# A change to a kernel

A Trainium2 kernel in raw Bass. Each change is traced through the code before it is run; then its result is given, and at the end why.

## The kernel

This version passes the check below. Parts that the changes do not touch are left out, as marked.

~~~python
import concourse.bass as bass
from concourse import mybir
from contextlib import ExitStack
import math
P = 128
N = 2500
E = 82500
F = 128
G = 100
L0 = 6
L1 = 3
TPG = 4
GE = TPG * P
S = 6
U = 18
Q = U // S
NG = -(-E // GE)
NIT = NG // U
assert NG % U == 0 and U % S == 0
EP = NG * GE
WIN = 32
KMAX = N // WIN + 1
CH = 512
NCH = -(-N // CH)
NP = NCH * CH
START_MAX = N
NCOL = N + WIN
NB = NP // P
# ... lines 29 to 34 stand in the diff
CUTOFF = 10.0
LN2 = math.log(2.0)
XCLAMP = 40.0
LN_EPS = 1e-5
EW_W1, EW_W2, EW_B1, EW_N = 0, F, 2 * F, 2 * F + 1
# ... lines 40 to 50 stand in the diff
        def psum(name, n):
            return [ctx.enter_context(nc.psum_tensor(f"{name}{i}", [P, 512], f32)) for i in range(n)]
        def sem(name):
            return ctx.enter_context(nc.semaphore(name))
        def slot_sems(name, n=S):
            return [sem(f"{name}{i}") for i in range(n)]
        hT = sb("hT", [P, NP])
        aggT = sb("aggT", [P, NP])
        ident = sb("ident", [P, P])
# ... lines 60 to 68 stand in the diff
        b2_rest = sb("b2_rest", [1, 2, F])
        b2_flat = sb("b2_flat", [1, 3, F], bf16)
        b2_parts = sb("b2_parts", [3, GE], bf16)
        node_w = sb("node_w", [P, NW_N])
        cb2_ln2 = sb("cb2_ln2", [P, 1])
# ... lines 74 to 77 left out
        base_f = sb("base_f", [P, NG])
        base_i = sb("base_i", [P, NG], i32)
        span_max = sb("span_max", [P, 1])
        span_i = sb("span_i", [P, 1], i32)
        span_s = sb("span_s", [P, 1], i32)
        passes = sb("passes", [P, 1], i32)
        counts = sb("counts", [P, NB + 1, NCOL], bf16)
        src_f = sb("src_f", [P, NG * TPG])
        scratch = counts[:, :, :].rearrange("p b n -> p (b n)").bitcast(f32)
# ... lines 87 to 92 stand in the diff
        ones_mat = sb("ones_mat", [P, P], bf16)
        rel_count = sb("rel_count", [P, BT])
# ... lines 95 to 98 left out
        attr = attr_buf[0:G]
        xT = attr_buf[:, 0:NCH, :].rearrange("p c n -> p (c n)")
        idx = sb("idx", [P, S, TPG], i32)
        rows = sb("rows", [P, S, GE])
        stage = rows[:, 0:NCH, :]
        rel_now = sb("rel_now", [P, U * TPG])
        cut_now = sb("cut_now", [P, U * TPG])
        win_now = sb("win_now", [P, WIN])
# ... lines 107 to 112 stand in the diff
        onehot = sb("onehot", [P, 2, HB * TPG, WIN])
        msg_flat = msg[:, :, :].rearrange("p b n -> p (b n)").bitcast(bf16)
        hi, mid, lo = parts = [src_hot[:, 0, :], src_hot[:, 1, :], msg_flat[:, 0:NP]]
        ps_h, ps_w, ps_a = (psum(name, 2) for name in ("ps_h", "ps_w", "ps_a"))
# ... lines 117 to 130 stand in the diff
                                                            ("mm2_", "msg_", "hot_", "agg_", "add_"))
        equal_done = slot_sems("equal_")
        exp_done = slot_sems("exp_")
        slices_set, win_set, count_slices = sem("slices_set"), sem("win_set"), sem("count_slices")
        tile_hot, tile_counted = slot_sems("tile_hot", TPG), slot_sems("tile_counted", TPG)
        count_added = sem("count_added")
        counts_ready = sem("counts_ready")
        hi_done, mid_done, lo_done, agg_sum, agg_in = (sem(s) for s in
            ("hi_done", "mid_done", "lo_done", "agg_sum", "agg_in"))
# ... lines 140 to 152 stand in the diff
        class Uses:
            def __init__(self, eng, n):
                self.eng, self.n, self.regs = eng, n, {}
            def value(self, u, scale=1, prime=1):
# ... lines 157 to 160 left out
            def wait(self, sems, u):
                self.eng.wait_ge(sems[u % S], self.value(u))
            def wait_count(self, sem, j):
                self.eng.wait_ge(sem, self.value(j * S))
            def wait_dma(self, sems, u, dmas=1):
                self.eng.wait_ge(sems[u % S], self.value(u, 16 * dmas, 0))
        def reached(c):
# ... lines 168 to 173 stand in the diff
        block = ctx.enter_context(nc.Block())
        @block.sync
        def _(sp):
# ... lines 177 to 184 stand in the diff
                    with sp.Fori(0, NIT) as it:
                        uses = Uses(sp, layer * (K * NIT) + k * NIT + it)
                        for u in range(U):
                            g = it * U + u
                            uses.wait(msg_done, u - S)
                            sp.dma_start(idx[:, u % S, :], src_d[bass.ds(g, 1)].rearrange("a p t -> (a p) t")
                                         ).then_inc(idx_in[u % S], 16)
                            if with_attr:
                                uses.wait(mm1_done, u - S)
# ... lines 194 to 215 stand in the diff
                sp.wait_ge(gin_w_free, g + 1)
                sp.dma_start(gin_w[:, :], gin_w_d[bass.ds(g, 1)].rearrange("a p t -> (a p) t")
                             ).then_inc(gin_w_in, 16)
                with sp.If(most > COUNT_MAX):
                    edge_loads(L0 + g, False)
# ... lines 221 to 239 stand in the diff
                        for u in range(U):
                            uses.wait_dma(idx_in, u)
                            uses.wait(msg_done, u - S)
# ... lines 243 to 257 stand in the diff
                pe.sem_inc(s, 1)
            def project(c, m, copied):
                pe.wait_ge(proj_copied, copied)
                for j in range(CH // P):
                    mm = pe.matmul(ps_t[c % 2][:, j * P:(j + 1) * P], hT[:, c * CH + j * P:c * CH + (j + 1) * P],
                                   m, start=True, stop=True)
                mm.then_inc(proj_done, 1)
# ... lines 265 to 269 left out
            K = load_passes(pe)
            def aggregate(uses, u, source):
                uses.wait(hot_done, u - u % HB)
                uses.wait(add_done, u - 2)
                for t in range(TPG):
                    mm = pe.matmul(ps_a[u % 2][:, 0:WIN], source[:, t * F:(t + 1) * F], onehot[:, u // HB % 2, u % HB * TPG + t, :],
                                   start=(t == 0), stop=(t == TPG - 1))
                mm.then_inc(agg_done[u % S], 1)
            def count_tile(uses, q):
# ... lines 279 to 282 left out
                for b in range(NB + 1):
                    src_side = src_hot[:, q % 2, b * P:(b + 1) * P] if b < NB else ones_mat[:, :]
                    mm = pe.matmul(ps_c[:, b * WIN:(b + 1) * WIN], src_side, dst_hot[:, j % 2, t, :],
# ... lines 286 to 295 stand in the diff
                                pe.wait_ge(b2_in, layer * (16 * TPG) + 16 * TPG)
                            if i < U:
                                uses.wait_dma(attr_in, i)
                                uses.wait(ssp_done, i - 2)
                                pe.matmul(ps_h[i % 2][:, :], edge_w[0:G, EW_W1:EW_W1 + F], attr[:, i % S, :],
                                          start=True, stop=True).then_inc(mm1_done[i % S], 1)
                            u = i - 2
                            if 0 <= u < U:
# ... lines 304 to 306 left out
                                for t in range(TPG):
                                    mm = pe.matmul(ps_w[u % 2][:, t * F:(t + 1) * F], hid[:, u % 3, t * P:(t + 1) * P],
                                                   edge_w[:, EW_W2:EW_W2 + F], start=False, stop=(t == TPG - 1))
                                mm.then_inc(mm2_done[u % S], 1)
                            u = i - 4
                            if u >= 0:
                                uses.wait(msg_done, u)
# ... lines 314 to 338 stand in the diff
                        pe.wait_ge(ln_sum, r * NCH + c + 1)
                        if c >= 2:
                            pe.wait_ge(ln_dev, r * NCH + c - 1)
                        pe.matmul(ps_h[c % 2][:, :], mean_mat[:, :], col(hT, c), start=True, stop=True
# ... lines 343 to 353 left out
            with pe.Fori(0, L1) as g:
# ... lines 355 to 365 left out
                with pe.Else():
                    for c in range(NCH):
                        for r, done in enumerate((hi_done, mid_done, lo_done)):
                            for b in range(NB):
# ... lines 370 to 376 left out
                                mm = pe.matmul(ps_t[c % 2][:, 0:reached(c)], parts[r][:, b * P:(b + 1) * P],
# ... lines 378 to 380 left out
                for c in range(NCH + 1):
# ... lines 382 to 387 left out
                    if c >= 1:
                        d = c - 1
                        pe.wait_ge(n_act, (g + L0) * NCH + d + 1)
                        if d >= 2:
                            pe.wait_ge(h_done, (g + L0) * NCH + d - 1)
                        pe.matmul(ps_w[d % 2][:, :], gin_w[:, GW_W2:GW_W2 + F], hid[:, d % 2, :],
                                  start=True, stop=True).then_inc(n_prod2, 1)
            layer_norm(1)
            for c in range(NCH):
                pe.wait_ge(ln_done, NCH + c + 1)
                project(c, ident[:, :], (L0 + L1 + 1) * NCH + c + 1)
# ... lines 399 to 442 stand in the diff
                        act.wait_ge(ln_dev, r * NCH + c + 1)
                        if c >= 2:
                            act.wait_ge(ln_var, r * NCH + c - 1)
                        act.activation(lg[:, c % 2, :], col(hT, c), ACT.Square).then_inc(ln_sq, 1)
                    if c >= 1:
# ... lines 448 to 451 left out
                        act.activation(ex[:, d % 2, :], ps_w[d % 2][:, :], ACT.Sqrt, bias=eps_col[:, :]
                                       ).then_inc(ln_std, 1)
            layer_norm(0)
            most = load_most_edges(act)
# ... lines 456 to 462 stand in the diff
                        if c < NCH:
                            act.wait_ge(proj_done, (g + (L0 + 1)) * NCH + c + 1)
                            act.copy(col(hi, c), ps_t[c % 2]).then_inc(hi_done, 1)
                        if c >= 1:
                            act.wait_ge(proj_copied, (g + (L0 + 1)) * NCH + c + 2)
                            act.copy(col(mid, c - 1), stage[:, c - 1, :]).then_inc(mid_done, 1)
                    act.wait_ge(agg_clear, g + (L0 + 1))
# ... lines 470 to 474 left out
                for c in range(NCH):
# ... lines 476 to 478 left out
                    act.activation(hid[:, c % 2, :], ps_h[c % 2][:, :], ACT.Relu,
                                   bias=gin_w[:, GW_B1:GW_B1 + 1]).then_inc(n_act, 1)
            layer_norm(1)
            for c in range(NCH):
                done = (L0 + L1 + 1) * NCH + c
# ... lines 484 to 487 left out
                act.dma_start(out_d[c * CH:c * CH + full * P, :].rearrange("(j p) f -> p j f", p=P),
                              stage[:, c, 0:full * F].rearrange("p (j f) -> p j f", f=F)).then_inc(out_done, 16)
# ... lines 490 to 493 left out
            act.wait_ge(out_done, 16 * (NCH + (1 if N % P else 0)))
        @block.vector
# ... lines 496 to 503 stand in the diff
            dve.wait_ge(pre, 1)
            grouped = dst_f[:, :].rearrange("p (g t) -> p g t", t=TPG)
            dve.tensor_reduce(base_f[:, :], grouped, AX.X, ALU.min)
# ... lines 507 to 512 stand in the diff
            dve.tensor_copy(src_f[:, :], src_i).then_inc(pre, 1)
            dve.wait_ge(ends_reduced, 1)
            dve.tensor_scalar(base_f[:, :], ends_all[:, 0, :], -1.0, None, ALU.mult).then_inc(pre, 1)
            dve.tensor_tensor(span, ends_all[:, 0, :], ends_all[:, 1, :], ALU.add).then_inc(pre, 1)
            dve.wait_ge(pre, 8)
            dve.tensor_reduce(span_max[:, :], span, AX.X, ALU.max).then_inc(pre, 1)
            dve.wait_ge(pre, 9)
            dve.tensor_copy(span_i[:, :], span_max[:, :]).then_inc(pre, 1)
            dve.wait_ge(pre, 10)
            dve.tensor_scalar(span_s[:, :], span_i[:, :], WIN.bit_length() - 1, None, ALU.arith_shift_right
                              ).then_inc(pre, 1)
            dve.wait_ge(pre, 11)
# ... lines 525 to 542 stand in the diff
                        t[:, first:first + tiles].unsqueeze(2).broadcast_to([P, tiles, WIN]))
            def match(u, signal):
                win, dst = windows_of(rel_now, u * TPG, HB * TPG)
                dve.tensor_tensor(onehot[:, u // HB % 2, :, :], win, dst, ALU.is_equal).then_inc(signal[u % S], 1)
# ... lines 547 to 566 left out
            def count_hot(uses, q):
                before = q - 2
                uses.wait_count(tile_counted[before % TPG], before // TPG)
                if q % TPG == 0:
                    win, dst = windows_of(rel_count, q, TPG)
# ... lines 572 to 574 left out
            def add_counts(uses, j, b):
# ... lines 576 to 579 left out
                dve.tensor_tensor(window, window, ps_c.rearrange("p (b w) -> p b w", w=WIN), ALU.add
                                  ).then_inc(count_added, 1)
            def iteration_slices(it, n):
# ... lines 583 to 589 stand in the diff
                    rest = b2_row[:, :] if r == 0 else b2_rest[:, r - 1, :]
                    dve.tensor_copy(b2_flat[:, r, :], rest).then_inc(b2_split, 1)
                    if r < 2:
# ... lines 593 to 600 stand in the diff
                        n = dve.snap(layer * (K * NIT) + k * NIT + it)
                        dve.wait_ge(win_set, (layer * K + k) * 2 + 2)
                        uses = Uses(dve, n)
# ... lines 604 to 609 stand in the diff
                                dve.tensor_scalar(xc[:, i % 2, :], ps_h[i % 2][:, :], edge_w[:, EW_B1:EW_B1 + 1],
                                                  XCLAMP, ALU.add, ALU.min).then_inc(clamp_done[i % S], 1)
                            u = i - 1
                            if 0 <= u < U:
                                uses.wait(log_done, u)
# ... lines 615 to 620 left out
                            if 0 <= u < U:
# ... lines 622 to 625 left out
                                dve.tensor_tensor(msg[:, u % 3, :], ps_w[u % 2][:, :], rows[:, u % S, :], ALU.mult
                                                  ).then_inc(msg_done[u % S], 1)
                                if u % HB == 0:
                                    weigh(uses, u)
                            if i in COUNT_STEP:
# ... lines 631 to 659 stand in the diff
                for c in range(NCH + 2):
                    if c < NCH:
# ... lines 662 to 664 left out
                    if c >= 2:
                        d = c - 2
                        dve.wait_ge(ln_std, r * NCH + d + 1)
                        dve.reciprocal(ex[:, d % 2, :], ex[:, d % 2, :]).then_inc(ln_inv, 1)
                        dve.wait_ge(ln_inv, r * NCH + d + 1)
                        dve.tensor_tensor(col(hT, d), col(hT, d), ex[:, d % 2, :], ALU.mult).then_inc(ln_done, 1)
                        if keep:
                            dve.wait_ge(ln_done, r * NCH + d + 1)
                            dve.tensor_copy(col(xT, d), col(hT, d)).then_inc(ln_keep, 1)
# ... lines 674 to 683 stand in the diff
            most = load_most_edges(dve)
            with dve.Fori(0, L1) as g:
                dve.wait_ge(gin_w_in, g * 16 + 16)
                dve.tensor_scalar(eps1[:, :], gin_w[:, GW_EPS:GW_EPS + 1], 1.0, None, ALU.add).then_inc(eps1_set, 1)
# ... lines 688 to 730 left out
def kernel(x, src, dst, edge_attr_100, edge_weight, L0_gnn_mlp_w1, L0_gnn_mlp_b1, L0_gnn_mlp_w2, L0_gnn_mlp_b2,
# ... lines 732 to 742 left out
    xT = np.ascontiguousarray(padded(arr(x), NP).T)
    src_g = np.ascontiguousarray(padded(arr(src), EP).reshape(NG, TPG, P).transpose(0, 2, 1))
    src_c = by_column(padded(arr(src), EP))
# ... lines 746 to 759 stand in the diff
    ident = np.eye(P, dtype=np.float32)
# ... lines 761 to 767 stand in the diff
        args.append(nc.dram_tensor(f"in_{name}", a.shape, mybir.dt.from_np(a.dtype), kind="ExternalInput").ap())
    out = nc.dram_tensor("out", (N, F), mybir.dt.float32, kind="ExternalOutput").ap()
    gnn_program(nc, *args, out)
    return run_bass_kernel_spmd(nc, [arrays], core_ids=[0]).results[0]["out"]
~~~

## The check

Each version is built for the chip and then run in the instruction-level simulator with its race detector on. The run must end, and the outputs must be finite and agree with the reference within bounds. A version can fail by a data race, a semaphore race, a deadlock, NaN or inf, wrong values, a read of memory that it has not written, or a refusal by the build. The simulator fills memory that was never written with NaN and refuses most reads of bytes that still belong to an earlier tile. The race detector takes semaphore waits and drains, with what follows from them, as order. Queue order serves between TensorE's matmuls and transposes, except in the row-tile case below; on another engine it does not order a compute instruction's write after an earlier compute instruction's read, whatever the distance. It also counts as data races, when nothing orders them, two engines on one PSUM bank and 32-partition quadrant, reads included; two matmuls from different row tiles of one tiling mode into one bank and quadrant; and two Pool instructions in which different Q7 cores both read or both write the same 16 partitions, the cores being counted from each operand's start partition. A wait on an engine's compute instruction covers its earlier compute instructions. Most reads of SBUF or PSUM bytes last written under another tensor's name are refused, padding included.

## Change 1, to the kernel above

~~~diff
--- before.py
+++ after.py
@@ -29,6 +29,8 @@
 HB = 2
 BG = NG // (L0 * NIT)
 BT = BG * TPG
+EARLY_AT = [(c + 1) * CH * NIT // N + 1 for c in range(NCH - 1)]
+assert len(set(EARLY_AT)) == NCH - 1 and EARLY_AT[-1] < NIT
 assert S % HB == 0 and U % HB == 0
 assert BG * L0 * NIT == NG and BG == Q
 COUNT_MAX = 255
@@ -40,11 +42,11 @@
 NW_CW2, NW_LIN, NW_NEXT, NW_CB2, NW_LB, NW_N = 0, F, 2 * F, 3 * F, 3 * F + 1, 3 * F + 2
 GW_W1, GW_W2, GW_B1, GW_B2, GW_EPS, GW_N = 0, F, 2 * F, 2 * F + 1, 2 * F + 2, 2 * F + 3
 COUNT_STEP = {1 + q + 2 * (q // TPG): q for q in range(BT)}
-def gnn_program(nc, xT_d, src_d, srcc_d, dst_d, ew_d, attr_d, edge_w_d, b2_d, first_w_d, node_w_d, gin_w_d, ident_d, iota_d, out_d):
+def gnn_program(nc, xT_d, src_d, srcc_d, dst_d, plan_d, ew_d, attr_d, edge_w_d, b2_d, first_w_d, node_w_d, gin_w_d, ident_d, iota_d, out_d):
     f32, i32, bf16, i16 = mybir.dt.float32, mybir.dt.int32, mybir.dt.bfloat16, mybir.dt.int16
     ACT, ALU, AX = mybir.ActivationFunctionType, mybir.AluOpType, mybir.AxisListType
     RMAX = bass.bass_isa.ReduceOp.max
-    table_d = nc.dram_tensor("node_table", [NP, F], f32, kind="Internal").ap()
+    table_d = [nc.dram_tensor(f"node_table{i}", [NP, F], f32, kind="Internal").ap() for i in range(2)]
     with ExitStack() as ctx:
         def sb(name, shape, dt=f32):
             return ctx.enter_context(nc.sbuf_tensor(name, shape, dt))
@@ -60,9 +62,13 @@
         mean_mat = sb("mean_mat", [P, P])
         ones3 = sb("ones3", [3, P], bf16)
         iota = sb("iota", [P, NP], i16)
-        half = sb("half", [P, 1])
+        half_col = sb("half_col", [P, 1])
         half_pi = sb("half_pi", [P, 1])
         eps_col = sb("eps_col", [P, 1])
+        plan = sb("plan", [P, NG + NIT])
+        early_now = sb("early_now", [P, NIT], i32)
+        slack = sb("slack", [P, 1])
+        sorted_dst = sb("sorted_dst", [P, 1])
         edge_w = sb("edge_w", [P, EW_N])
         b1_ln2 = sb("b1_ln2", [P, 1])
         b2_row = sb("b2_row", [1, F])
@@ -87,6 +93,10 @@
         dst_i, src_i, len_raw, len_mask = (scratch[:, i * NG * TPG:(i + 1) * NG * TPG] for i in range(4))
         dst_i, src_i = dst_i.bitcast(i32), src_i.bitcast(i32)
         ends, ends_all, span = (scratch[:, (4 * TPG + 2 * i) * NG:(4 * TPG + min(2 * i + 2, 5)) * NG] for i in range(3))
+        TABLES, ALL = (4 * TPG + 5) * NG, (NB + 1) * NCOL // 2
+        CLEAR_ACT = TABLES + 2 * NP
+        CLEAR_DVE = CLEAR_ACT + 5000
+        CLEAR_POOL = CLEAR_DVE + 4800
         ends, ends_all = (t.rearrange("p (a g) -> p a g", a=2) for t in (ends, ends_all))
         src_hot = sb("src_hot", [P, 2, NP], bf16)
         dst_hot = sb("dst_hot", [P, 2, TPG, WIN], bf16)
@@ -107,6 +117,7 @@
         xc = sb("xc", [P, 2, GE])
         first_w = xc[:, 1, 0:F]
         ex = sb("ex", [P, 2, GE])
+        stage_one = ex[:, 0, :]
         lg = sb("lg", [P, 2, GE])
         hid = sb("hid", [P, 3, GE])
         msg = sb("msg", [P, 3, GE])
@@ -117,14 +128,17 @@
         ps_pair = ctx.enter_context(nc.psum_tensor("ps_pair", [P, 1024], f32))
         ps_t = [ps_pair[:, 0:512], ps_pair[:, 512:1024]]
         ps_c = ps_pair[:, 0:(NB + 1) * WIN]
-        dst_in, first_in, consts_in, consts_set = sem("dst_in"), sem("first_in"), sem("consts_in"), sem("consts_set")
+        dst_in, first_in, plan_in, consts_in, consts_set = (sem(s) for s in
+            ("dst_in", "first_in", "plan_in", "consts_in", "consts_set"))
         pre = sem("pre")
         ends_reduced, cosine_done, ready = sem("ends_reduced"), sem("cosine_done"), sem("ready")
         edge_w_in, node_w_in, gin_w_in = sem("edge_w_in"), sem("node_w_in"), sem("gin_w_in")
         b2_split, b2_in = sem("b2_split"), sem("b2_in")
-        node_w_free, gin_w_free = sem("node_w_free"), sem("gin_w_free")
+        gin_w_free = sem("gin_w_free")
         b1_set, cb2_set, eps1_set = sem("b1_set"), sem("cb2_set"), sem("eps1_set")
-        table_in = slot_sems("table_in", NCH)
+        table_in = sem("table_in")
+        early_set, act_cleared, pool_cleared, dve_cleared = (sem(s) for s in
+            ("early_set", "act_cleared", "pool_cleared", "dve_cleared"))
         attr_in, idx_in, rows_in = slot_sems("attr_in"), slot_sems("idx_in"), slot_sems("rows_in")
         mm1_done, clamp_done, log_done, ssp_done = (slot_sems(s) for s in ("mm1_", "clamp_", "log_", "ssp_"))
         mm2_done, msg_done, hot_done, agg_done, add_done = (slot_sems(s) for s in
@@ -140,13 +154,13 @@
         proj_done, proj_copied = sem("proj_done"), sem("proj_copied")
         n_prod1, n_clamp, n_exp, n_act, n_ssp, n_prod2 = (sem(s) for s in
             ("n_prod1", "n_clamp", "n_exp", "n_act", "n_ssp", "n_prod2"))
-        x_in = sem("x_in")
+        x_in, h_kept = sem("x_in"), sem("h_kept")
         h_done, agg_clear, z_done = sem("h_done"), sem("agg_clear"), sem("z_done")
         ln_sum, ln_mean, ln_dev, ln_sq, ln_var, ln_std, ln_inv, ln_done, ln_keep = (sem(s) for s in
             ("ln_sum", "ln_mean", "ln_dev", "ln_sq", "ln_var", "ln_std", "ln_inv", "ln_done", "ln_keep"))
         out_done = sem("out_done")
         gate = sem("gate")
-        table_rows = table_d.rearrange("(c j p) f -> c p j f", j=CH // P, p=P)
+        table_rows = [t.rearrange("(c j p) f -> c p j f", j=CH // P, p=P) for t in table_d]
         def load_passes(eng):
             eng.wait_ge(ready, 1)
             return eng.value_load(passes[0:1, 0:1], min_val=1, max_val=KMAX)
@@ -168,6 +182,8 @@
             return min(CH, NCOL - c * CH)
         def col(t, c):
             return t[:, c * CH:(c + 1) * CH]
+        def load_early(eng, it, least=0):
+            return eng.value_load(early_now[0:1, bass.ds(it, 1)], min_val=least, max_val=NCH - 1)
         def load_most_edges(eng):
             eng.wait_ge(counts_ready, 1)
             return eng.value_load(most_edges_i[0:1, 0:1], min_val=0, max_val=COUNT_MAX + 1)
@@ -177,8 +193,19 @@
             sp.dma_start(dst_i, dst_d).then_inc(dst_in, 16)
             sp.dma_start(first_w, first_w_d).then_inc(first_in, 16)
             sp.dma_start(hT[:, :], xT_d).then_inc(first_in, 16)
+            sp.dma_start(plan[:, :], plan_d).then_inc(plan_in, 16)
             for t, s in ((len_raw, ew_d), (src_i, srcc_d), (ident, ident_d), (iota, iota_d)):
                 sp.dma_start(t[:, :], s).then_inc(consts_in, 16)
+            def edge_weights(layer):
+                sp.dma_start(edge_w[:, :], edge_w_d[bass.ds(layer, 1)].rearrange("a p t -> (a p) t")
+                             ).then_inc(edge_w_in, 16)
+                sp.dma_start(b2_row[:, :], b2_d[bass.ds(layer, 1)].rearrange("a p t -> (a p) t")
+                             ).then_inc(edge_w_in, 16)
+                sp.wait_ge(b2_split, layer * 5 + 5)
+                for t in range(TPG):
+                    sp.dma_start(b2_parts[:, t * F:(t + 1) * F], b2_flat[0:1, :, :]).then_inc(b2_in, 16)
+            sp.dma_start(node_w[:, :], node_w_d[0]).then_inc(node_w_in, 16)
+            edge_weights(0)
             K = load_passes(sp)
             def edge_loads(layer, with_attr):
                 with sp.Fori(0, K) as k:
@@ -194,22 +221,13 @@
                                 sp.dma_start(attr[:, u % S, :], attr_d[bass.ds(g, 1)].rearrange("a p t -> (a p) t")
                                              ).then_inc(attr_in[u % S], 16)
             with sp.Fori(0, L0) as layer:
-                sp.wait_ge(add_done[(U - 1) % S], layer * (K * (NIT * Q)) + 1)
-                sp.dma_start(edge_w[:, :], edge_w_d[bass.ds(layer, 1)].rearrange("a p t -> (a p) t")
-                             ).then_inc(edge_w_in, 16)
-                sp.dma_start(b2_row[:, :], b2_d[bass.ds(layer, 1)].rearrange("a p t -> (a p) t")
-                             ).then_inc(edge_w_in, 16)
-                sp.wait_ge(b2_split, layer * 5 + 5)
-                for t in range(TPG):
-                    sp.dma_start(b2_parts[:, t * F:(t + 1) * F], b2_flat[0:1, :, :]).then_inc(b2_in, 16)
-                sp.wait_ge(node_w_free, layer + 1)
-                sp.wait_ge(proj_done, layer * NCH + NCH)
-                sp.dma_start(node_w[:, :], node_w_d[bass.ds(layer, 1)].rearrange("a p t -> (a p) t")
-                             ).then_inc(node_w_in, 16)
                 edge_loads(layer, True)
+                sp.wait_ge(add_done[(U - 1) % S], (layer + 1) * (K * (NIT * Q)) + 1)
+                edge_weights(layer + 1)
             sp.wait_ge(add_done[(U - 1) % S], L0 * (K * (NIT * Q)) + 1)
             sp.dma_start(xT, xT_d).then_inc(x_in, 16)
-            sp.wait_ge(node_w_free, L0 + 1)
+            sp.wait_ge(b2_in, 16 * TPG * (L0 + 1))
+            sp.wait_ge(node_w_in, 16 * (L0 + 1))
             sp.wait_ge(proj_done, (L0 + 1) * NCH)
             most = load_most_edges(sp)
             with sp.Fori(0, L1) as g:
@@ -221,19 +239,20 @@
         @block.gpsimd
         def _(pool):
             pool.memset(half_pi[:, :], math.pi / 2).then_inc(consts_set, 1)
-            pool.memset(half[:, :], 0.5).then_inc(consts_set, 1)
+            pool.memset(half_col[:, :], 0.5).then_inc(consts_set, 1)
             pool.memset(ones3[:, :], 1.0).then_inc(consts_set, 1)
             pool.memset(ones_mat[:, :], 1.0).then_inc(consts_set, 1)
             pool.memset(mean_mat[:, :], 1.0 / F).then_inc(consts_set, 1)
             pool.memset(eps_col[:, :], LN_EPS).then_inc(consts_set, 1)
+            pool.memset(scratch[:, CLEAR_DVE:CLEAR_POOL], 0.0).then_inc(pool_cleared, 1)
             pool.wait_ge(pre, 3)
             pool.partition_all_reduce(ends_all[:, :, :].rearrange("p a g -> p (a g)"),
                                       ends[:, :, :].rearrange("p a g -> p (a g)"), P, RMAX).then_inc(ends_reduced, 1)
+            pool.memset(scratch[:, CLEAR_POOL:ALL], 0.0).then_inc(pool_cleared, 1)
             K = load_passes(pool)
-            def gather(layer, tables):
-                for c in range(NCH):
-                    pool.wait_ge(table_in[c], tables * 16)
-                    pool.sem_inc(gate, 1)
+            def gather(layer, tables, half):
+                pool.wait_ge(table_in, tables * (16 * NCH))
+                pool.sem_inc(gate, 1)
                 with pool.Fori(0, K) as k:
                     with pool.Fori(0, NIT) as it:
                         uses = Uses(pool, layer * (K * NIT) + k * NIT + it)
@@ -243,15 +262,17 @@
                             pool.sem_inc(gate, 1)
                             for t in range(TPG):
                                 pool.indirect_dma_start(
-                                    out=rows[:, u % S, t * F:(t + 1) * F], out_offset=None, in_=table_d[:, :],
+                                    out=rows[:, u % S, t * F:(t + 1) * F], out_offset=None, in_=table_d[half][:, :],
                                     in_offset=bass.IndirectOffsetOnAxis(ap=idx[:, u % S, t:t + 1], axis=0),
                                 ).then_inc(rows_in[u % S], 16)
-            with pool.Fori(0, L0) as layer:
-                gather(layer, layer + 1)
+            with pool.Fori(0, L0 // 2) as pair:
+                for half in range(2):
+                    layer = pool.snap(pair * 2 + half)
+                    gather(layer, layer + 1, half)
             most = load_most_edges(pool)
             with pool.If(most > COUNT_MAX):
                 with pool.Fori(L0, L0 + L1) as layer:
-                    gather(layer, layer + 2)
+                    gather(layer, layer + 2, 0)
         @block.tensor
         def _(pe):
             for s in mm1_done + mm2_done + agg_done + tile_counted:
@@ -286,10 +307,29 @@
                                    start=(t == 0 and b % (512 // WIN) == 0), stop=(t == TPG - 1),
                                    skip_group_check=True)
                 mm.then_inc(tile_counted[t], 1)
+            def node_chunk(start, done):
+                pe.matmul(ps_h[0][:, :], node_w[:, NW_CW2:NW_CW2 + F], aggT[:, bass.ds(start, CH)],
+                          start=True, stop=True).then_inc(n_prod1, 1)
+                pe.wait_ge(n_ssp, done)
+                pe.matmul(ps_w[0][:, :], node_w[:, NW_LIN:NW_LIN + F], hid[:, 0, :], start=True, stop=True
+                          ).then_inc(n_prod2, 1)
+                pe.wait_ge(h_done, done)
+                pe.wait_ge(proj_copied, done + (NCH + 1))
+                for j in range(CH // P):
+                    mm = pe.matmul(ps_t[0][:, j * P:(j + 1) * P], hid[:, 1, j * P:(j + 1) * P],
+                                   node_w[:, NW_NEXT:NW_NEXT + F], start=True, stop=True)
+                mm.then_inc(proj_done, 1)
+            pe.wait_ge(early_set, 1)
             with pe.Fori(0, L0) as layer:
                 with pe.Fori(0, K) as k:
                     with pe.Fori(0, NIT) as it:
                         uses = Uses(pe, layer * (K * NIT) + k * NIT + it)
+                        with pe.If(load_early(pe, it) > 0):
+                            early = load_early(pe, it, 1)
+                            start = pe.snap(early * CH - CH)
+                            pe.wait_ge(node_w_in, layer * 16 + 16)
+                            uses.wait(add_done, -1)
+                            node_chunk(start, layer * NCH + early)
                         for i in range(U + 4):
                             if i == 0:
                                 pe.wait_ge(edge_w_in, layer * 32 + 32)
@@ -314,25 +354,30 @@
                                 aggregate(uses, u, msg[:, u % 3, :])
                             if i - 1 in COUNT_STEP:
                                 count_tile(uses, COUNT_STEP[i - 1])
-                pe.wait_ge(node_w_in, layer * 16 + 16)
-                pe.wait_ge(add_done[(U - 1) % S], (layer + 1) * (K * (NIT * Q)) + 1)
-                for c in range(NCH + 2):
-                    if c < NCH:
-                        if c >= 2:
-                            pe.wait_ge(n_ssp, layer * NCH + c - 1)
-                        pe.matmul(ps_h[c % 2][:, :], node_w[:, NW_CW2:NW_CW2 + F], col(aggT, c),
-                                  start=True, stop=True).then_inc(n_prod1, 1)
-                    d = c - 1
-                    if 0 <= d < NCH:
-                        pe.wait_ge(n_ssp, layer * NCH + d + 1)
-                        if d >= 2:
-                            pe.wait_ge(h_done, layer * NCH + d - 1)
-                        pe.matmul(ps_w[d % 2][:, :], node_w[:, NW_LIN:NW_LIN + F], hid[:, d % 2, :],
-                                  start=True, stop=True).then_inc(n_prod2, 1)
-                    d = c - 2
-                    if d >= 0:
-                        pe.wait_ge(h_done, layer * NCH + d + 1)
-                        project(d, node_w[:, NW_NEXT:NW_NEXT + F], layer * NCH + NCH + d + 1)
+                with pe.If(load_early(pe, NIT - 1) > 0):
+                    pe.wait_ge(node_w_in, layer * 16 + 16)
+                    pe.wait_ge(add_done[(U - 1) % S], (layer + 1) * (K * (NIT * Q)) + 1)
+                    node_chunk((NCH - 1) * CH, layer * NCH + NCH)
+                with pe.Else():
+                    pe.wait_ge(node_w_in, layer * 16 + 16)
+                    pe.wait_ge(add_done[(U - 1) % S], (layer + 1) * (K * (NIT * Q)) + 1)
+                    for c in range(NCH + 2):
+                        if c < NCH:
+                            if c >= 2:
+                                pe.wait_ge(n_ssp, layer * NCH + c - 1)
+                            pe.matmul(ps_h[c % 2][:, :], node_w[:, NW_CW2:NW_CW2 + F], col(aggT, c),
+                                      start=True, stop=True).then_inc(n_prod1, 1)
+                        d = c - 1
+                        if 0 <= d < NCH:
+                            pe.wait_ge(n_ssp, layer * NCH + d + 1)
+                            if d >= 2:
+                                pe.wait_ge(h_done, layer * NCH + d - 1)
+                            pe.matmul(ps_w[d % 2][:, :], node_w[:, NW_LIN:NW_LIN + F], hid[:, d % 2, :],
+                                      start=True, stop=True).then_inc(n_prod2, 1)
+                        d = c - 2
+                        if d >= 0:
+                            pe.wait_ge(h_done, layer * NCH + d + 1)
+                            project(d, node_w[:, NW_NEXT:NW_NEXT + F], layer * NCH + NCH + d + 1)
             def layer_norm(r):
                 for c in range(NCH + 1):
                     if c < NCH:
@@ -399,44 +444,77 @@
         @block.scalar
         def _(act):
             act.preload_act_table_set("natural_log_exp_and_others")
+            act.wait_ge(agg_clear, 1)
+            act.copy(scratch[:, TABLES:TABLES + NP], aggT[:, :]).then_inc(act_cleared, 1)
+            act.copy(scratch[:, TABLES + NP:CLEAR_ACT], aggT[:, :]).then_inc(act_cleared, 1)
             act.sem_inc(proj_copied, 2)
             for s in exp_done + log_done:
                 act.sem_inc(s, 1)
-            def project(table, c):
+            def store(rows_of_chunk, c, copies, half):
+                def to(table):
+                    act.wait_ge(proj_copied, copies + 2)
+                    act.dma_start(table_rows[table][bass.ds(c, 1)].rearrange("c p j f -> (c p) j f"),
+                                  rows_of_chunk.rearrange("p (j f) -> p j f", f=F)).then_inc(table_in, 16)
+                if isinstance(half, int):
+                    to(half)
+                else:
+                    with act.If(half > 0):
+                        to(1)
+                    with act.Else():
+                        to(0)
+            def project(table, c, half):
                 act.wait_ge(proj_done, table * NCH + c + 1)
                 act.copy(stage[:, c, :], ps_t[c % 2]).then_inc(proj_copied, 1)
-                act.wait_ge(proj_copied, table * NCH + c + 3)
-                act.dma_start(table_rows[c], stage[:, c, :].rearrange("p (j f) -> p j f", f=F)
-                              ).then_inc(table_in[c], 16)
+                store(stage[:, c, :], c, table * NCH + c + 1, half)
             for c in range(NCH):
-                project(0, c)
+                project(0, c, 0)
             act.wait_ge(consts_set, 6)
             act.wait_ge(pre, 4)
             act.activation(cut[:, :], cut[:, :], ACT.Sin, bias=half_pi[:, :], scale=-math.pi / CUTOFF
                            ).then_inc(cosine_done, 1)
             act.preload_act_table_set("natural_log_exp_and_others")
             K = load_passes(act)
+            def node_chunk(c, done, half):
+                act.wait_ge(n_clamp, done)
+                act.activation(xc[:, 0, :], xc[:, 0, :], ACT.Exp).then_inc(n_exp, 1)
+                act.wait_ge(n_exp, done)
+                act.activation(lg[:, 0, :], xc[:, 0, :], ACT.Ln, bias=half_col[:, :], scale=0.5).then_inc(n_act, 1)
+                act.wait_ge(proj_done, done + NCH)
+                act.wait_ge(table_in, (done + (NCH - 1)) * 16)
+                act.copy(stage_one, ps_t[0]).then_inc(proj_copied, 1)
+                store(stage_one, c, done + NCH, half)
+            act.wait_ge(early_set, 1)
             with act.Fori(0, L0) as layer:
+                next_half = act.snap((layer + 1) & 1)
                 with act.Fori(0, K) as k:
                     with act.Fori(0, NIT) as it:
                         uses = Uses(act, layer * (K * NIT) + k * NIT + it)
+                        with act.If(load_early(act, it) > 0):
+                            early = load_early(act, it, 1)
+                            node_chunk(act.snap(early - 1), layer * NCH + early, next_half)
                         for u in range(U):
                             uses.wait(clamp_done, u)
-                            act.activation(ex[:, u % 2, :], xc[:, u % 2, :], ACT.Exp).then_inc(exp_done[u % S], 1)
+                            act.activation(xc[:, u % 2, :], xc[:, u % 2, :], ACT.Exp).then_inc(exp_done[u % S], 1)
                             uses.wait(exp_done, u)
-                            act.activation(lg[:, u % 2, :], ex[:, u % 2, :], ACT.Ln, bias=half[:, :], scale=0.5
+                            act.activation(lg[:, u % 2, :], xc[:, u % 2, :], ACT.Ln, bias=half_col[:, :], scale=0.5
                                            ).then_inc(log_done[u % S], 1)
-                for c in range(NCH + 2):
-                    if c < NCH:
-                        act.wait_ge(n_clamp, layer * NCH + c + 1)
-                        act.activation(ex[:, c % 2, :], xc[:, c % 2, :], ACT.Exp).then_inc(n_exp, 1)
-                        act.wait_ge(n_exp, layer * NCH + c + 1)
-                        act.activation(lg[:, c % 2, :], ex[:, c % 2, :], ACT.Ln, bias=half[:, :], scale=0.5
-                                       ).then_inc(n_act, 1)
-                    if c >= 2:
-                        project(layer + 1, c - 2)
-            for c in range(NCH):
-                act.wait_ge(table_in[c], 16 * (L0 + 1))
+                with act.If(load_early(act, NIT - 1) > 0):
+                    node_chunk(NCH - 1, layer * NCH + NCH, next_half)
+                with act.Else():
+                    for c in range(NCH + 2):
+                        if c < NCH:
+                            act.wait_ge(n_clamp, layer * NCH + c + 1)
+                            act.activation(xc[:, c % 2, :], xc[:, c % 2, :], ACT.Exp).then_inc(n_exp, 1)
+                            act.wait_ge(n_exp, layer * NCH + c + 1)
+                            act.activation(lg[:, c % 2, :], xc[:, c % 2, :], ACT.Ln, bias=half_col[:, :], scale=0.5
+                                           ).then_inc(n_act, 1)
+                        if c >= 2:
+                            project(layer + 1, c - 2, next_half)
+                act.wait_ge(proj_done, layer * NCH + 2 * NCH)
+                act.wait_ge(h_kept, layer * NCH + NCH + 1)
+                act.dma_start(node_w[:, :], node_w_d[bass.ds(layer + 1, 1)].rearrange("a p t -> (a p) t")
+                              ).then_inc(node_w_in, 16)
+            act.wait_ge(table_in, (L0 + 1) * NCH * 16)
             def layer_norm(r):
                 for c in range(NCH + 1):
                     if c < NCH:
@@ -456,7 +534,7 @@
             with act.Fori(0, L1) as g:
                 with act.If(most > COUNT_MAX):
                     for c in range(NCH):
-                        project(g + (L0 + 1), c)
+                        project(g + (L0 + 1), c, 0)
                     act.sem_inc(agg_in, NCH)
                 with act.Else():
                     for c in range(NCH + 1):
@@ -496,8 +574,9 @@
         def _(dve):
             for s in clamp_done + ssp_done + msg_done + equal_done + hot_done + add_done + tile_hot + [count_added]:
                 dve.sem_inc(s, 1)
-            dve.sem_inc(node_w_free, 1)
             dve.sem_inc(gin_w_free, 1)
+            dve.sem_inc(h_kept, 1)
+            dve.memset(aggT[:, :], 0.0).then_inc(agg_clear, 1)
             dve.wait_ge(dst_in, 16)
             dst_f = rel
             dve.tensor_copy(dst_f[:, :], dst_i).then_inc(pre, 1)
@@ -507,6 +586,7 @@
             dve.tensor_reduce(ends[:, 1, :], grouped, AX.X, ALU.max).then_inc(pre, 1)
             dve.wait_ge(pre, 2)
             dve.tensor_scalar(ends[:, 0, :], base_f[:, :], -1.0, None, ALU.mult).then_inc(pre, 1)
+            dve.memset(scratch[:, CLEAR_ACT:CLEAR_DVE], 0.0).then_inc(dve_cleared, 1)
             dve.wait_ge(consts_in, 16 * 4)
             dve.tensor_scalar(cut[:, :], len_raw, 0.0, CUTOFF, ALU.max, ALU.min).then_inc(pre, 1)
             dve.tensor_scalar(len_mask, len_raw, 0.0, None, ALU.is_ge).then_inc(pre, 1)
@@ -525,18 +605,30 @@
             dve.tensor_scalar(passes[:, :], span_s[:, :], 1.0, None, ALU.add).then_inc(pre, 1)
             dve.wait_ge(pre, 12)
             dve.sem_inc(ready, 1)
+            dve.wait_ge(plan_in, 16)
+            dve.tensor_tensor(plan[:, 0:NG], base_f[:, :], plan[:, 0:NG], ALU.subtract).then_inc(pre, 1)
+            dve.tensor_scalar(sorted_dst[:, :], span_max[:, :], float(WIN), None, ALU.is_lt).then_inc(pre, 1)
+            dve.wait_ge(pre, 14)
+            dve.tensor_reduce(slack[:, :], plan[:, 0:NG], AX.X, ALU.min).then_inc(pre, 1)
+            dve.wait_ge(pre, 15)
+            dve.scalar_tensor_tensor(out=sorted_dst[:, :], in0=slack[:, :], scalar=0.0, in1=sorted_dst[:, :],
+                                     op0=ALU.is_ge, op1=ALU.mult).then_inc(pre, 1)
+            dve.wait_ge(pre, 16)
+            dve.tensor_scalar(early_now[:, :], plan[:, NG:NG + NIT], sorted_dst[:, :], None, ALU.mult
+                              ).then_inc(early_set, 1)
             dve.tensor_tensor(grouped, grouped, base_f[:, :].unsqueeze(2).broadcast_to([P, NG, TPG]),
                               ALU.subtract).then_inc(pre, 1)
             dve.scalar_tensor_tensor(out=len_raw, in0=len_raw, scalar=CUTOFF, in1=len_mask,
                                      op0=ALU.is_le, op1=ALU.mult).then_inc(pre, 1)
             dve.wait_ge(cosine_done, 1)
             dve.tensor_scalar(cut[:, :], cut[:, :], 1.0, 0.5, ALU.add, ALU.mult).then_inc(pre, 1)
-            dve.wait_ge(pre, 15)
+            dve.wait_ge(pre, 19)
             dve.tensor_tensor(cut[:, :], cut[:, :], len_raw, ALU.mult).then_inc(pre, 1)
-            dve.memset(aggT[:, :], 0.0).then_inc(agg_clear, 1)
-            dve.wait_ge(pre, 16)
-            dve.memset(scratch, 0.0).then_inc(pre, 1)
-            dve.wait_ge(pre, 17)
+            dve.wait_ge(pre, 20)
+            dve.memset(scratch[:, 0:TABLES], 0.0).then_inc(dve_cleared, 1)
+            dve.wait_ge(act_cleared, 2)
+            dve.wait_ge(pool_cleared, 2)
+            dve.wait_ge(dve_cleared, 2)
             K = load_passes(dve)
             def windows_of(t, first, tiles):
                 return (win_now[:, :].unsqueeze(1).broadcast_to([P, tiles, WIN]),
@@ -583,7 +675,7 @@
                 dve.tensor_copy(rel_now[:, :], rel[:, bass.ds(it * (U * TPG), U * TPG)]).then_inc(slices_set, 1)
                 dve.tensor_copy(cut_now[:, :], cut[:, bass.ds(it * (U * TPG), U * TPG)]).then_inc(slices_set, 1)
                 dve.wait_ge(slices_set, n * 2 + 2)
-            with dve.Fori(0, L0) as layer:
+            def prepare_edge_weights(layer):
                 dve.wait_ge(edge_w_in, layer * 32 + 32)
                 dve.tensor_scalar(b1_ln2[:, :], edge_w[:, EW_B1:EW_B1 + 1], -LN2, None, ALU.add).then_inc(b1_set, 1)
                 for r in range(3):
@@ -593,8 +685,27 @@
                         dve.wait_ge(b2_split, layer * 5 + 2 * r + 1)
                         dve.tensor_tensor(b2_rest[:, r, :], rest, b2_flat[:, r, :], ALU.subtract).then_inc(b2_split, 1)
                         dve.wait_ge(b2_split, layer * 5 + 2 * r + 2)
+            def node_chunk(start, done, next_layer=None):
+                dve.wait_ge(n_prod1, done)
+                dve.tensor_scalar(xc[:, 0, :], ps_h[0][:, :], node_w[:, NW_CB2:NW_CB2 + 1], XCLAMP, ALU.add, ALU.min
+                                  ).then_inc(n_clamp, 1)
+                dve.wait_ge(n_act, done)
+                dve.scalar_tensor_tensor(out=hid[:, 0, :], in0=ps_h[0][:, :], scalar=cb2_ln2[:, :],
+                                         in1=lg[:, 0, :], op0=ALU.add, op1=ALU.max).then_inc(n_ssp, 1)
+                dve.wait_ge(n_prod2, done)
+                dve.wait_ge(h_kept, done)
+                for out, signal in ((hid[:, 1, :], h_done), (hT[:, bass.ds(start, CH)], h_kept)):
+                    dve.scalar_tensor_tensor(out=out, in0=ps_w[0][:, :], scalar=node_w[:, NW_LB:NW_LB + 1],
+                                             in1=hT[:, bass.ds(start, CH)], op0=ALU.add, op1=ALU.add
+                                             ).then_inc(signal, 1)
+            prepare_edge_weights(0)
+            with dve.Fori(0, L0) as layer:
+                dve.wait_ge(node_w_in, layer * 16 + 16)
+                dve.tensor_scalar(cb2_ln2[:, :], node_w[:, NW_CB2:NW_CB2 + 1], -LN2, None, ALU.add
+                                  ).then_inc(cb2_set, 1)
                 with dve.Fori(0, K) as k:
                     dve.wait_ge(b1_set, layer + 1)
+                    dve.wait_ge(cb2_set, layer + 1)
                     dve.wait_ge(agg_clear, layer + 1)
                     window_starts(k, layer * K + k)
                     with dve.Fori(0, NIT) as it:
@@ -604,6 +715,9 @@
                         iteration_slices(it, n)
                         counted = dve.snap(layer * NIT + it)
                         count_slices_now(counted, n)
+                        with dve.If(load_early(dve, it) > 0):
+                            early = load_early(dve, it, 1)
+                            node_chunk(dve.snap(early * CH - CH), layer * NCH + early)
                         for i in range(U + 5):
                             if i < U:
                                 uses.wait(mm1_done, i)
@@ -631,29 +745,28 @@
                                 count_hot(uses, COUNT_STEP[i])
                             if i - 2 in COUNT_STEP and COUNT_STEP[i - 2] % TPG == TPG - 1:
                                 add_counts(uses, COUNT_STEP[i - 2] // TPG, counted)
-                dve.wait_ge(node_w_in, layer * 16 + 16)
-                dve.tensor_scalar(cb2_ln2[:, :], node_w[:, NW_CB2:NW_CB2 + 1], -LN2, None, ALU.add
-                                  ).then_inc(cb2_set, 1)
-                dve.wait_ge(cb2_set, layer + 1)
-                for c in range(NCH + 2):
-                    if c < NCH:
-                        dve.wait_ge(n_prod1, layer * NCH + c + 1)
-                        dve.tensor_scalar(xc[:, c % 2, :], ps_h[c % 2][:, :], node_w[:, NW_CB2:NW_CB2 + 1],
-                                          XCLAMP, ALU.add, ALU.min).then_inc(n_clamp, 1)
-                    if 1 <= c <= NCH:
-                        d = c - 1
-                        dve.wait_ge(n_act, layer * NCH + d + 1)
-                        dve.scalar_tensor_tensor(out=hid[:, d % 2, :], in0=ps_h[d % 2][:, :], scalar=cb2_ln2[:, :],
-                                                 in1=lg[:, d % 2, :], op0=ALU.add, op1=ALU.max).then_inc(n_ssp, 1)
-                    if c >= 2:
-                        d = c - 2
-                        dve.wait_ge(n_prod2, layer * NCH + d + 1)
-                        dve.scalar_tensor_tensor(out=col(hT, d), in0=ps_w[d % 2][:, :],
-                                                 scalar=node_w[:, NW_LB:NW_LB + 1], in1=col(hT, d),
-                                                 op0=ALU.add, op1=ALU.add).then_inc(h_done, 1)
-                dve.wait_ge(h_done, layer * NCH + NCH)
-                dve.sem_inc(node_w_free, 1)
+                with dve.If(load_early(dve, NIT - 1) > 0):
+                    node_chunk((NCH - 1) * CH, layer * NCH + NCH)
+                with dve.Else():
+                    for c in range(NCH + 2):
+                        if c < NCH:
+                            dve.wait_ge(n_prod1, layer * NCH + c + 1)
+                            dve.tensor_scalar(xc[:, c % 2, :], ps_h[c % 2][:, :], node_w[:, NW_CB2:NW_CB2 + 1],
+                                              XCLAMP, ALU.add, ALU.min).then_inc(n_clamp, 1)
+                        if 1 <= c <= NCH:
+                            d = c - 1
+                            dve.wait_ge(n_act, layer * NCH + d + 1)
+                            dve.scalar_tensor_tensor(out=hid[:, d % 2, :], in0=ps_h[d % 2][:, :], scalar=cb2_ln2[:, :],
+                                                     in1=lg[:, d % 2, :], op0=ALU.add, op1=ALU.max).then_inc(n_ssp, 1)
+                        if c >= 2:
+                            d = c - 2
+                            dve.wait_ge(n_prod2, layer * NCH + d + 1)
+                            dve.scalar_tensor_tensor(out=col(hT, d), in0=ps_w[d % 2][:, :],
+                                                     scalar=node_w[:, NW_LB:NW_LB + 1], in1=col(hT, d),
+                                                     op0=ALU.add, op1=ALU.add).then_inc(h_done, 1)
+                    dve.sem_inc(h_kept, NCH)
                 dve.memset(aggT[:, :], 0.0).then_inc(agg_clear, 1)
+                prepare_edge_weights(layer + 1)
             def layer_norm(r, keep):
                 for c in range(NCH):
                     dve.tensor_tensor(col(hT, c), col(hT, c), col(xT, c), ALU.add).then_inc(ln_sum, 1)
@@ -674,10 +787,11 @@
             uses = Uses(dve, L0 * (K * NIT))
             uses.wait_count(count_added, -1)
             dve.tensor_reduce(most_edges[:, :], counts[:, NB, 0:N], AX.X, ALU.max).then_inc(pre, 1)
-            dve.wait_ge(pre, 18)
+            dve.wait_ge(pre, 21)
             dve.tensor_scalar(most_edges_i[:, :], most_edges[:, :], float(COUNT_MAX + 1), None, ALU.min
                               ).then_inc(counts_ready, 1)
             dve.wait_ge(x_in, 16)
+            dve.wait_ge(h_kept, L0 * NCH + 1)
             dve.wait_ge(proj_done, (L0 + 1) * NCH)
             layer_norm(0, True)
             dve.wait_ge(ln_keep, NCH)
@@ -746,14 +860,21 @@
     dst_c = by_column(padded(arr(dst), EP, N))
     ew_c = by_column(padded(arr(edge_weight), EP))
     attr = np.ascontiguousarray(padded(arr(edge_attr_100), EP).reshape(NG, GE, G).transpose(0, 2, 1))
+    plan = np.zeros((P, NG + NIT), np.float32)
+    for c, it in enumerate(EARLY_AT):
+        plan[:, it * U:NG] = (c + 1) * CH
+        plan[:, NG + it] = c + 1
     w1 = np.zeros((L0, P, F), np.float32)
     w1[:, :G] = arr(L0_gnn_mlp_w1)
     edge_w = np.concatenate([w1, arr(L0_gnn_mlp_w2), arr(L0_gnn_mlp_b1)[:, :, None]], axis=2)
     first_w = np.ascontiguousarray(arr(L0_gnn_conv_w1)[0])
     next_w = np.roll(arr(L0_gnn_conv_w1), -1, axis=0)
+    edge_w = np.concatenate([edge_w, edge_w[:1]])
     b2_row = np.ascontiguousarray(arr(L0_gnn_mlp_b2)[:, None, :])
+    b2_row = np.concatenate([b2_row, b2_row[:1]])
     node_w = np.concatenate([arr(L0_gnn_conv_w2), arr(L0_gnn_lin_w), next_w, arr(L0_gnn_conv_b2)[:, :, None],
                              arr(L0_gnn_lin_b)[:, :, None]], axis=2)
+    node_w = np.concatenate([node_w, node_w[:1]])
     eps = np.ascontiguousarray(np.broadcast_to(arr(L1_gnn_eps)[:, None, None], (L1, P, 1)))
     gin_w = np.concatenate([arr(L1_gnn_W1), arr(L1_gnn_W2), arr(L1_gnn_b1)[:, :, None],
                             arr(L1_gnn_b2)[:, :, None], eps], axis=2)
@@ -761,7 +882,7 @@
     iota = np.ascontiguousarray(np.broadcast_to(np.arange(NP, dtype=np.int16), (P, NP)))
     nc = bacc.Bacc("TRN2", target_bir_lowering=False, num_devices=1)
     arrays, args = {}, []
-    for name, a in (("xT", xT), ("src", src_g), ("src_by_column", src_c), ("dst", dst_c), ("edge_len", ew_c), ("attr", attr),
+    for name, a in (("xT", xT), ("src", src_g), ("src_by_column", src_c), ("dst", dst_c), ("plan", plan), ("edge_len", ew_c), ("attr", attr),
                     ("edge_w", edge_w), ("b2_row", b2_row), ("first_w", first_w), ("node_w", node_w), ("gin_w", gin_w),
                     ("ident", ident), ("iota", iota)):
         arrays[f"in_{name}"] = a
~~~

### Trace

1. Hunks in order.
- Constants: NIT = 9, NCH = 5, `EARLY_AT` = [2, 4, 6, 8].
- Signature and `table_d`: two DRAM tables replace one.
- SBUF: `plan`, `early_now`, `slack`, `sorted_dst`; `half` becomes `half_col`.
- Scratch split into clear ranges; `stage_one = ex[:, 0, :]`.
- Semaphores: `plan_in`, one `table_in`, `early_set`, `act_cleared`, `pool_cleared`, `dve_cleared`, `h_kept`; `node_w_free` goes.
- SP: plan load, `edge_weights(layer + 1)` after each layer.
- Pool: two scratch memsets, gathers alternate halves.
- PE, ACT, DVE: `node_chunk` inside the edge loop behind `load_early`, a tail If/Else; ACT loads `node_w`, Exp works in place on `xc`.
- DVE: plan arithmetic, `pre` renumbered, `prepare_edge_weights`.
- Host: plan array, weight arrays padded to L0 + 1 rows.

2. Constants. NG = 162, NIT = 9. (c+1)*512*9//2500+1 gives 2, 4, 6, 8; four distinct values, the last below 9. Both asserts hold. `edge_w_d[ds(6, 1)]` and `node_w_d[ds(6, 1)]` exist because of the concatenated row.

3. Scratch. TABLES = 21*162 = 3402, CLEAR_ACT = 8522, CLEAR_DVE = 13522, CLEAR_POOL = 18322, ALL = 26586. The ranges tile the buffer and `span` ends at 3402, so no early clear touches live tables. ACT reads `aggT` after `agg_clear` 1, and DVE waits `act_cleared` 2 before any add. The low part is cleared after `pre` 20.

4. Does `pre` still count? Through `passes` it reaches 12. The plan subtraction gives 13, `is_lt` 14, the reduce 15, the combine 16, grouped 17, `len_raw` 18, `cut` 19, the product 20, `most_edges` 21. Waits 14, 15, 16, 19, 20, 21 agree with that.

5. Space. The new tensors are 684 + 36 + 4 + 4 bytes per partition. Declarations are left out, so the total cannot be formed; growth is small.

6. Is the early test sound? At `it` = 2, chunk 0 is consumed; plan requires every base from group 36 on to be at least 512. The span test limits K to 1. Later windows start beyond the chunk. With destinations sorted and spread evenly, group 36 begins near node 558, so the early path is live.

7. In-place Exp on `xc`: the clamp of i rewrites `xc[:, i % 2]`, which the Ln of i-2 reads. DVE has executed `uses.wait(log_done, u)` with u = i-2 in trip i-1. Ordered.

8. PSUM. `ps_t[0]` shares a bank with `ps_c`. PE enters with `uses.wait(add_done, -1)`; the last `add_counts` is at i = 18, and the last add comes after the message of u = 17, whose waits follow it in DVE order, so it is covered. After the chunk, `count_tile` runs first at i = 2, after `uses.wait(ssp_done, 0)`, which follows `log_done` 0, which follows ACT's copy of `ps_t[0]`. The same wait covers DVE's second read of `ps_w[0]` before PE writes that bank at u = 0.

9. Counters. For the first early chunk done = 1: `proj_copied` needs 7 = 2 + 5. `table_in` needs 5*16 before `stage_one` is rewritten, exactly all stores issued so far. Pool asks (layer+1)*80, and no store of the next table precedes the layer's first gathers. At the last chunk of layer 0, done = 5: `h_kept` must be 5, and 1 + 4 supplies it.

10. Table halves. Layer 0 gathers from 0 and stores to 1; layer 5 gathers from 1 and stores to 0, which the fallback gathers also use. The DMA that reads `stage` is complete before the next gather writes `rows`.

11. Weights. The ACT load of `node_w` waits for `proj_done` 5*layer+10 and `h_kept` 5*layer+6, so PE and DVE reads are finished. SP reloads `edge_w` after the layer's last `add_done`; the `edge_w_in` wait thereby orders DVE's rewrite of `b1_ln2`. SP's first `edge_weights(0)` waits for DVE, whose own inputs were already issued, so no cycle forms.

12. DVE `node_chunk`, the tail pair. The instructions are, for `(hid[:, 1, :], h_done)` then `(hT[:, bass.ds(start, CH)], h_kept)`:
`scalar_tensor_tensor(out=out, in0=ps_w[0], ..., in1=hT[:, bass.ds(start, CH)])`.
Call them A and B. A reads hT columns start to start+511. B writes those same 512 columns. Is B's write ordered after A's read?

13. The waits before the pair are `n_prod2` ≥ done and `h_kept` ≥ done. For done = 1, `h_kept` ≥ 1 is already met by `dve.sem_inc(h_kept, 1)`; for done = 2 it covers only the previous chunk's B. Neither concerns the present A. Inside the Python loop nothing stands between A and B: no `wait_ge(h_done, done)`, no drain. A increments `h_done`, but in `node_chunk` only PE waits on it, and B waits for nothing from PE.

14. Does queue order help? The check's rule is that on engines other than TensorE it does not order a write after an earlier read, whatever the distance. The Trainium skill's VectorE page also warns that the DRAIN between two Vector instructions is not a data-visibility fence. B reading and writing the same elements itself is harmless; A against B is the conflict. The removed code had one in-place instruction per chunk, so this pair is new.

15. Is it executed? With sorted destinations it runs first in layer 0, `it` = 2, start = 0, and again for every early chunk and the tail. Only a failed span test or failed slack would send all chunks to Else. The inputs are not printed, but K counts passes of one 32-wide window per group, which makes sense for sorted destinations.

16. Remaining: DVE's next write of `hid[:, 1]` in the edge loop follows `mm1_done`, later on PE than the projection that reads it. `cb2_ln2` is rewritten after `node_w_in`, which follows `h_kept`. Both hold.

17. Weighing. Counters, banks and tables close. The one open place is the unordered write of hT by the second tail instruction after the first one's read. Values would probably be right, but the race detector is expected to report it at the first early chunk. Forecast: a data race.

Verdict before the run: it fails with a data race (chance of passing: 14 in 100).

### Result

The version passed the check.

## Why change 1 passed

A near version failed with a semaphore race:

~~~text
SemaphoreRace: The program ends on core 0 but no engine of the core is ordered after these semaphore increments. Wait for each on core 0 before the program ends (a plain Pool drain also waits for Pool's own DMAs):
  semaphore $113 b2_in: SP (I-391) (incremented it to 400), SP (I-392) (incremented it to 416), SP (I-393) (incremented it to 432), SP (I-394) (incremented it to 448)
~~~

From that version to this one:

~~~diff
--- before.py
+++ after.py
@@ -227,4 +227,5 @@
             sp.wait_ge(add_done[(U - 1) % S], L0 * (K * (NIT * Q)) + 1)
             sp.dma_start(xT, xT_d).then_inc(x_in, 16)
+            sp.wait_ge(b2_in, 16 * TPG * (L0 + 1))
             sp.wait_ge(node_w_in, 16 * (L0 + 1))
             sp.wait_ge(proj_done, (L0 + 1) * NCH)
~~~

The narrowest tested place is the end of the program. SP now calls `edge_weights(0)` and then `edge_weights(layer + 1)` in each of six layers, so the b2 copies run seven times. Each call adds 4*16 = 64 to `b2_in`, 448 in all. PE waits only for `layer * (16 * TPG) + 16 * TPG`, at most 384, because no layer uses the seventh set.

The near version lacked `sp.wait_ge(b2_in, 16 * TPG * (L0 + 1))`. Its message names exactly the four leftover increments, to 400, 416, 432 and 448. The rule comes from the message: some engine must be ordered after every DMA's semaphore increment before the program ends. The added wait asks for 448 and supplies that order.

The other surplus loads are covered. `prepare_edge_weights(layer + 1)` waits for `edge_w_in` up to 224, and SP waits for `node_w_in` 112, one initial load plus six.

Why the `hid`/`hT` pair drew no report is not pinned. No wait stands between the two instructions, and whether the early branch ran is not shown, since the inputs are not printed. Both read `hT` before the second overwrites it, so in queue order the values are right. The simulator pass does not settle how the chip orders them.

The trace in hindsight. Steps 12 to 15 and 17 made the forecast. They rightly saw no wait between the two instructions of `for out, signal in (...)`, but turned that into a nearly certain report. Step 15 assumed that the branch runs, from what "makes sense"; `early_now` depends on `sorted_dst` and `slack`, so the printed code leaves it conditional on inputs. Step 14 also leaned on the DRAIN warning, which concerns a read after a write; the pair here is a write after a read. The stated check rule did support suspicion, and the result does not show whether that rule was exercised.

Step 11 visited the weights but not the seventh `b2_in` group. Setting `edge_weights(layer + 1)` beside PE's last wait of 384 shows 64 unconsumed counts, closed only by `sp.wait_ge(b2_in, 16 * TPG * (L0 + 1))`. That was the risk to name. The counts in steps 2, 3, 4 and 9 stand on recount.

To carry over. When a change prefetches one set beyond the last use, total each DMA semaphore it raises and find a wait for the final value before the program ends. A suspected race inside a data-dependent branch needs the branch shown to run before it is called certain.
